# A change to a kernel

A Trainium2 kernel in raw Bass. Each change is traced through the code before it is run; then its result is given, and at the end why.

## The inputs

The reference program's inputs, by name, type and shape:

~~~text
x: float32 [4, 512, 256]
ctx_1024: float32 [4, 512, 256]
itok_BxS2_4_31999: int32 [4, 512]
ctxb_2048x64: float32 [4, 512, 64]
mask_1xS2_bf0: bool [1, 512]
L0_xattn_m_norm_w: float32 [256]
L0_xattn_in_proj_w: float32 [256, 1288]
L0_xattn_conv_w: float32 [768, 4]
L0_xattn_conv_b: float32 [768]
L0_xattn_dt_bias: float32 [8]
L0_xattn_A_log: float32 [8]
L0_xattn_D_skip: float32 [8]
L0_xattn_gnorm_w: float32 [512]
L0_xattn_out_proj_w: float32 [512, 256]
L0_xattn_ca_ln_w: float32 [256]
L0_xattn_ca_ln_b: float32 [256]
L0_xattn_Wq: float32 [256, 256]
L0_xattn_Wk: float32 [256, 256]
L0_xattn_Wv: float32 [256, 256]
L0_xattn_Wo: float32 [256, 256]
L1_xattn_W_q: float32 [256, 128]
L1_xattn_W_k: float32 [256, 128]
L1_xattn_W_v: float32 [256, 128]
L1_xattn_W_o: float32 [128, 256]
L1_xattn_w1: float32 [256, 256]
L1_xattn_b1: float32 [256]
L1_xattn_w2: float32 [256, 256]
L1_xattn_b2: float32 [256]
L2_xattn_q_norm_g: float32 [256]
L2_xattn_q_norm_b: float32 [256]
L2_xattn_kv_norm_g: float32 [256]
L2_xattn_kv_norm_b: float32 [256]
L2_xattn_Wq: float32 [256, 256]
L2_xattn_Wk: float32 [256, 256]
L2_xattn_Wv: float32 [256, 256]
L2_xattn_Wo: float32 [256, 256]
L2_xattn_bo: float32 [256]
L3_xattn_A: float32 [64, 64]
L3_xattn_Bmat: float32 [256, 64]
L3_xattn_Cmat: float32 [64, 256]
L3_xattn_W_in: float32 [256, 256]
L3_xattn_b_in: float32 [256]
L3_xattn_W_qkv: float32 [768, 256]
L3_xattn_b_qkv: float32 [768]
L3_xattn_W_o: float32 [256, 256]
L3_xattn_b_o: float32 [256]
L3_xattn_W_prog: float32 [256, 64]
L3_xattn_b_prog: float32 [256]
L3_xattn_g1: float32 [256]
L3_xattn_beta1: float32 [256]
L3_xattn_g2: float32 [256]
L3_xattn_beta2: float32 [256]
~~~

## The kernel

This version passes the check below. Parts that the changes do not touch are left out, as marked.

~~~python
from contextlib import ExitStack
import numpy as np
import concourse.bass as bass
from concourse import mybir
F32 = mybir.dt.float32
BF16 = mybir.dt.bfloat16
I32 = mybir.dt.int32
ALU = mybir.AluOpType
ACT = mybir.ActivationFunctionType
AX = mybir.AxisListType.X
P = 128
NB = 4
T = 512
D = 256
KD = D // P
# ... lines 16 to 21 stand in the diff
NST = 128
HM = 8
HP = DI // HM
XBC = DI + 2 * NST
XG = XBC // P
# ... lines 27 to 49 left out
QUADS = [(G, q) for G, (c, li, b) in enumerate(STAGES) for q in range(LAYERS[li].quads)]
NQ = len(QUADS)
TURN = NQ // NCH
FIRST_QUAD = [min(i for i, (g, _) in enumerate(QUADS) if g == G) for G in range(NS)]
OCTETS = [(G, w) for G, (c, li, b) in enumerate(STAGES) for w in range(LAYERS[li].quads // 2)]
OCTET_AT = {gw: o for o, gw in enumerate(OCTETS)}
# ... lines 56 to 66 left out
def pack_plan():
    sizes = [
        ("ident", P), ("neghalf", 1), ("inv512", 1),
        ("kvg2", KD), ("kvb2", KD), ("g31", KD), ("b31", KD), ("bk3", KD),
        ("mnorm", KD), ("gnorm", 4), ("convw", XG * CONV), ("convb", XG), ("dtb", HM), ("alog", HM), ("dskip", HM),
# ... lines 72 to 88 left out
PLAN, NPACK = pack_plan()
CUTS = [0] + [PLAN[name][0] for name in ("wk0", "wv0", "inw", "wq0")] + [NPACK]
def after_steps(li):
    step = dict(rd=0, rdT=1, on=2, wo=2, add=3)
# ... lines 93 to 95 left out
    step.update(xT=tp + 1, q=tp + 1, qT=tp + 2, u_hT=tp + 2, u_u=tp + 2, u_out=tp + 3)
# ... lines 97 to 101 left out
for _o, (_G, _w) in enumerate(OCTETS):
# ... lines 103 to 114 left out
def build(nc, x, ctx_in, probs, maskf, pack, kd, vd, out):
    with ExitStack() as stack:
# ... lines 117 to 119 left out
        def sem(name):
            if name not in sems:
                sems[name] = stack.enter_context(nc.semaphore(name))
            return sems[name]
        W = sb("W", [P, NPACK])
        def w(name, parts=None):
            a, n = PLAN[name]
            v = W[:, a:a + n]
            return v if parts is None else v.rearrange("p (k n) -> p k n", k=parts)
# ... lines 129 to 131 left out
        def wide(ap, n):
            return ap.unsqueeze(2).to_broadcast([P, ap.shape[1], n])
# ... lines 134 to 142 left out
        m_rows = sb("m_rows", [P, T], BF16)
# ... lines 144 to 147 left out
        negA = sb("negA", [P, HM])
# ... lines 149 to 154 left out
        arena = sb("arena", [P, 18944])
# ... lines 156 to 167 left out
        keep = UTraw[:, 12 * NT * HM:12 * NT * HM + T]
# ... lines 169 to 172 left out
        xc = [a1.take(XG * T).rearrange("p (g t) -> p g t", g=XG) for _ in range(NB)]
# ... lines 174 to 184 left out
        dts = UTraw[:, 0:12 * NT * HM].rearrange("p (i a h) -> p i a h", i=12, a=NT)
        Hst = SSraw[:, :].rearrange("p (b n) -> p b n", b=NB)
        a2 = Carve(arena[:, rest:17920])
        class Room:
            def __init__(self, at, seg, i):
                self.y, self.y2, self.xdt, self.zt, self.xr, self.xw, uT = (at.take(DI) for _ in range(7))
                self.uT = uT.rearrange("p (k n) -> p k n", k=4)
                self.seg = seg.rearrange("p (h n) -> p h n", h=HM)
                self.BG = sb(f"BG{i}", [P, 2, P])
                self.st = sb(f"stm{i}", [P, 4])
        seg0 = a2.take(HM * P)
        seg1 = a2.take(HM * P)
        rooms = [Room(Carve(W[:, PLAN["wk0"][0]:PLAN["wprog3"][0]]), seg0, 0), Room(a2, seg1, 1)]
        dAm = sb("dAm", [P, HM, P])
        dec = sb("dec", [P, 3, NT, HM])
# ... lines 200 to 216 left out
        ps = stack.enter_context(nc.psum_tensor("ps", [P, 8, 512], F32))
        bank = [[ps[:, 4 * s + i, :] for i in range(4)] for s in range(2)]
# ... lines 219 to 223 left out
        item = [ps[:, 6, :], ps[:, 7, :]]
        def item_of(k, j):
            b, at = divmod(k, NCH)
            return None if at == 0 else (b, 2 * (at - 1) + j)
        def number(bg):
            return bg[0] * XG + bg[1]
# ... lines 230 to 233 left out
        def first_bank(b):
            return bank[0][(b + 1) % NB]
# ... lines 236 to 248 left out
        def _(sp):
# ... lines 250 to 268 left out
            for k in range(NT):
                b, kt = divmod(k, NCH)
# ... lines 271 to 282 left out
            for G, (c, li, b) in enumerate(STAGES):
# ... lines 284 to 290 left out
            for i in range((NCH - 1) * NB):
                sp.wait_ge(sem("o_row"), i + 1)
                c, b = divmod(i, NB)
# ... lines 294 to 299 left out
        def _(pool):
# ... lines 301 to 304 left out
            pool.memset(ones_b[:, :], 1.0).then_inc(sem("zeroed"), 1)
            for i in range(NF):
                ins = pool.memset(xpad[i][:, 0:CONV - 1], 0.0)
            ins.then_inc(sem("zeroed"), 1)
# ... lines 309 to 316 left out
            def sum_probs():
                pool.wait_ge(sem("pb_in"), 16)
                nc.gpsimd.tensor_tensor(pbs, pb[:, :, 0, :], pb[:, :, 1, :], ALU.add).then_inc(sem("mod_pb"), 1)
                for i in range(2, NCH):
                    pool.wait_ge(sem("mod_pb"), i - 1)
                    nc.gpsimd.tensor_tensor(pbs, pbs, pb[:, :, i, :], ALU.add).then_inc(sem("mod_pb"), 1)
            def gate_root(k):
                t = rooms[k % 2].st
# ... lines 325 to 327 left out
                nc.gpsimd.tensor_scalar(t[:, 1:2], t[:, 0:1], 1.0 / DI, 4.0 * EPS, ALU.mult, ALU.add).then_inc(sem("m2_ve"), 1)
# ... lines 329 to 336 left out
            for k in range(NT):
                if k + 2 < NT:
                    c_root(k + 2)
                if k % NCH == NCH - 1 and k + 1 < NT:
# ... lines 341 to 349 stand in the diff
            pool.wait_ge(sem("m_soft"), 19)
            pool.wait_ge(sem("par1"), 16)
            masked_dA(0)
            for k in range(NT):
                if k + 1 < NT:
                    pool.wait_ge(sem("m_rows"), 2 * k + 1)
# ... lines 356 to 366 left out
            pool.memset(UT[:, 0, :], 0.0).then_inc(sem("zeroed"), 1)
# ... lines 368 to 383 left out
        def _(act):
# ... lines 385 to 397 left out
            def ctx_keys(k):
                X, s = side[k % 2], k % 2
                act.wait_ge(sem("c_proj"), 4 * k + 2)
                if k >= 2:
                    act.wait_ge(sem(f"c_st{s}"), 32 * (k // 2))
                nc.scalar.copy(KS[s][:, 3:5, :], X[2][:, 0:D].rearrange("p (g n) -> p g n", g=2))
                for g in range(2):
                    nc.scalar.activation(KS[s][:, 5 + g, :], X[2][:, D + g * P:D + (g + 1) * P],
                                         ACT.Identity, bias=col("bk3", g))
            def ctx_values(k):
                act.wait_ge(sem("c_proj"), 4 * k + 3)
                nc.scalar.copy(VS[k % 2][:, 0:384], side[k % 2][0][:, 0:384]).then_inc(sem("c_act"), 1)
            def keep_xT(b):
                act.wait_ge(sem("xt_tp"), 2 * b + 1)
                if b == 0:
                    act.wait_ge(sem("zeroed"), 2)
                nc.scalar.activation(XT[b][:, 0, :], item[0], ACT.Identity, scale=col("mnorm", 0)).then_inc(sem("xt_act"), 1)
            def keep_item(k, j):
                if item_of(k, j) is None:
                    return
                f = number(item_of(k, j))
                act.wait_ge(sem("m_in"), f + 1)
                if f >= NF:
                    act.wait_ge(sem("m_silu"), f - NF + 1)
                g = f % XG
                nc.scalar.copy(xpad[f % NF][:, CONV - 1:], item[j])
                nc.scalar.activation(acc[f % NF], item[j], ACT.Identity, bias=col("convb", g),
                                     scale=col("convw", g * CONV + CONV - 1)).then_inc(sem("m_fa"), 1)
            def silu(k, j):
                if item_of(k, j) is None:
                    return
                f = number(item_of(k, j))
                b, g = divmod(f, XG)
                act.wait_ge(sem("m_fc"), (f + 1) * (CONV - 1))
                if f == (NB - 1) * XG:
                    act.wait_ge(sem("mask_rows"), 16 * 12)
                nc.scalar.activation(xc[b][:, g, :], acc[f % NF], ACT.Silu).then_inc(sem("m_silu"), 1)
            ctx_ev(0)
            for k in range(NT):
                if k:
                    keep_item(k - 1, 1)
                if k + 1 < NT:
                    ctx_ev(k + 1)
# ... lines 441 to 460 stand in the diff
                act.wait_ge(sem("L0_xtp"), b + 1)
                for kk in range(KD):
                    ins = nc.scalar.activation(first_xT_of[b][:, kk, :], first_bank(b)[:, kk * P:(kk + 1) * P], ACT.Identity,
                                               bias=col("lnb0", kk), scale=col("lng0", kk))
                ins.then_inc(sem("L0_xT"), 1)
            def first_qT(b):
# ... lines 467 to 484 stand in the diff
                    elif k >= 2:
# ... lines 486 to 491 stand in the diff
                        act.wait_ge(sem("m_out"), k - 2)
                    nc.scalar.copy(rooms[(k - 1) % 2].uT.rearrange("p k n -> p (k n)"), bank[(k - 1) % 2][1]).then_inc(sem("m_uT"), 1)
                if k < NT:
                    act.wait_ge(sem("m_xr"), k + 1)
                    for h in range(HM):
# ... lines 497 to 503 stand in the diff
                        for b in FIRST_AT[NT - 2]:
                            first_xT(b)
                        for b in FIRST_AT[NT - 2]:
                            first_qT(b)
                    if k < FT:
                        act.wait_ge(sem("m_xdt"), k + 1)
                    for h in range(HM if k < FT else 0):
                        ins = nc.scalar.activation(r.xw[:, h * HP:(h + 1) * HP], r.xdt[:, h * HP:(h + 1) * HP], ACT.Identity,
                                                   scale=dec[:, 1, k, h:h + 1])
                    if k < FT:
                        ins.then_inc(sem("m_xw"), 1)
# ... lines 515 to 521 stand in the diff
                act.wait_ge(sem("m_utp"), NT)
                act.wait_ge(sem("m_out"), NT - 2)
                nc.scalar.copy(rooms[(NT - 1) % 2].uT.rearrange("p k n -> p (k n)"), bank[(NT - 1) % 2][1]).then_inc(sem("m_uT"), 1)
# ... lines 525 to 605 left out
            def weights_of(Q, a):
# ... lines 607 to 610 left out
                nc.scalar.activation(Pr[:, a, :], ps[:, a, :], ACT.Exp, bias=nmax[:, u % 32:u % 32 + 1],
# ... lines 612 to 667 left out
        def _(dve):
            def mask_parts():
                nc.vector.tensor_scalar(m_tmp[:, 0, :], m_row[:, :].bitcast(I32), -1e9, None, ALU.mult).then_inc(sem("mod_dve"), 1)
# ... lines 671 to 680 left out
            def mod_rows():
                dve.wait_ge(sem("mod_mm"), 2)
                nc.vector.tensor_tensor(cm[S3:, :], item[0][S3:S3 + NB, 0:D], w("bprog3")[S3:S3 + NB, :],
                                        ALU.add).then_inc(sem("mod_dve"), 1)
            own = dict(stats=0, sums=0)
            def norm_stats(kind, n, i, src):
# ... lines 687 to 691 left out
                nc.vector.tensor_scalar(st[i][:, 8:9], st[i][:, 7:8], EPS, None, ALU.add).then_inc(sem(f"{kind}_ve"), 1)
            def norm_rows(kind, n, i, src, dst):
                dve.wait_ge(sem(f"{kind}_rs"), n)
                nc.vector.tensor_scalar(dst, src, st[i][:, 6:7], st[i][:, 9:10], ALU.subtract,
                                        ALU.mult).then_inc(sem(f"{kind}_nrm"), 1)
# ... lines 697 to 703 left out
            def ctx_keys(k):
                X, s, kt = side[k % 2], k % 2, k % NCH
                dve.wait_ge(sem("c_proj"), 4 * k + 1)
                if k >= 2:
                    dve.wait_ge(sem(f"c_st{s}"), 32 * (k // 2))
                nc.vector.tensor_tensor(KS[s][:, 0:2, :], X[1][:, 0:256].rearrange("p (g n) -> p g n", g=2),
                                        keep[:, kt * P:(kt + 1) * P].unsqueeze(1).to_broadcast([P, 2, P]), ALU.mult)
                nc.vector.tensor_copy(KS[s][:, 2, :], X[1][:, 256:384]).then_inc(sem("c_keys"), 1)
            def ctx_values(k):
                X, s = side[k % 2], k % 2
                dve.wait_ge(sem("c_proj"), 4 * k + 4)
                nc.vector.tensor_copy(VS[s][:, 384:640], X[1][:, 0:256])
                dve.wait_ge(sem("c_act"), k + 1)
                if k == 0:
                    dve.wait_ge(sem("par_v"), 16)
                nc.vector.tensor_tensor(VS[s][:, 640:896], X[1][:, 256:512], w("bv3"), ALU.add).then_inc(sem("c_dve"), 1)
            def x_square(k):
                b, c = divmod(k, NCH)
# ... lines 722 to 725 left out
                nc.vector.tensor_tensor_reduce(out=NX[:, c, :], in0=RES[:, c * NB + b, :], in1=RES[:, c * NB + b, :],
                                               scale=1.0, scalar=0.0, op0=ALU.mult, op1=ALU.add,
                                               accum_out=stx[:, 0, b, c:c + 1]).then_inc(sem("x_ss"), 1)
                if c == NCH - 1:
                    dve.wait_ge(sem("x_ss"), k + 1)
                    nc.vector.tensor_scalar(stx[:, 1, b, :], stx[:, 0, b, :], 1.0 / D, EPS, ALU.mult,
                                            ALU.add).then_inc(sem("x_ve"), 1)
            def x_rows(b):
                dve.wait_ge(sem("x_rs"), b + 1)
                for c in range(NCH):
                    ins = nc.vector.tensor_scalar(NX[:, c, :], RES[:, c * NB + b, :], stx[:, 2, b, c:c + 1], None, ALU.mult)
                ins.then_inc(sem("x_nrm"), 1)
            def keep_xT(b):
                dve.wait_ge(sem("xt_tp"), 2 * b + 2)
                nc.vector.tensor_scalar(XT[b][:, 1, :], item[1], col("mnorm", 1), None, ALU.mult).then_inc(sem("xt_dve"), 1)
            def conv(k, j):
                if item_of(k, j) is None:
                    return
                f = number(item_of(k, j))
                g = f % XG
                dve.wait_ge(sem("m_fa"), f + 1)
                for i in range(CONV - 1):
                    if i:
                        dve.wait_ge(sem("m_fc"), f * (CONV - 1) + i)
                    nc.vector.scalar_tensor_tensor(acc[f % NF], xpad[f % NF][:, i:i + T], col("convw", g * CONV + i),
                                                   acc[f % NF], ALU.mult, ALU.add).then_inc(sem("m_fc"), 1)
            def out_weights():
                dve.wait_ge(sem("par1"), 16)
                for k in range(4):
                    ins = nc.vector.tensor_scalar(w("outw", 4)[:, k, :], w("outw", 4)[:, k, :], col("gnorm", k), None, ALU.mult)
                ins.then_inc(sem("weights"), 1)
            def late_weights():
                dve.wait_ge(sem("par_late"), 16)
                nc.vector.tensor_scalar(at2[0:S3, 0:S3], W[0:S3, PLAN["at3"][0]:PLAN["at3"][0] + S3], 0.5, None, ALU.mult)
                nc.vector.tensor_scalar(bq3[:, :], w("bq3"), L3.scale, None, ALU.mult)
                nc.vector.tensor_scalar(half16q[:, :], w("half16"), L1.scale, None, ALU.mult)
                nc.vector.tensor_copy(cm[0:S3, :], W[0:S3, PLAN["cmat3"][0]:PLAN["cmat3"][0] + D]).then_inc(sem("weights"), 1)
            d = lambda k: dts[:, k, :, :]
            def time_steps(b):
                dve.wait_ge(sem("m_dt0"), b + 1)
                ins = nc.vector.tensor_tensor(dts[:, 0, b::NB, :], item[0][:, 0:NCH * HM].rearrange("p (c h) -> p c h", c=NCH),
                                              w("dtb").unsqueeze(1).to_broadcast([P, NCH, HM]), ALU.add)
                ins.then_inc(sem("m_dt"), 1)
            def softplus_front():
                dve.wait_ge(sem("m_dt"), NB)
# ... lines 771 to 777 stand in the diff
                nc.vector.reciprocal(d(9), d(4)).then_inc(sem("m_soft"), 1)
                dve.wait_ge(sem("m_soft"), 5)
                nc.vector.tensor_tensor(d(5), d(3), d(9), ALU.mult).then_inc(sem("m_soft"), 1)
                dve.wait_ge(sem("m_soft"), 6)
# ... lines 782 to 790 stand in the diff
                nc.vector.scalar_tensor_tensor(d(10), d(8), 2.0, d(1), ALU.mult, ALU.add).then_inc(sem("m_soft"), 1)
                dve.wait_ge(sem("m_exp"), 2)
                nc.vector.tensor_scalar(negA[:, :], negA[:, :], -1.0, None, ALU.mult).then_inc(sem("m_exp"), 1)
                dve.wait_ge(sem("m_exp"), 3)
                dve.wait_ge(sem("m_soft"), 18)
                nc.vector.tensor_tensor(d(11), d(10), negA[:, :].unsqueeze(1).to_broadcast([P, NT, HM]),
                                        ALU.mult).then_inc(sem("m_soft"), 1)
# ... lines 798 to 802 left out
            nc.vector.tensor_scalar(keep, keep.bitcast(I32), -1.0, 1.0, ALU.mult, ALU.add)
# ... lines 804 to 806 left out
            dve.wait_ge(sem("zeroed"), 2)
            for k in range(NT):
                b, at = divmod(k, NCH)
                if k == NCH:
                    mod_rows()
                if at == 1:
# ... lines 813 to 819 stand in the diff
                    conv(k - 1, 1)
# ... lines 821 to 830 stand in the diff
                    x_rows(b + 1)
                else:
                    ctx_values(k)
                    if b + 1 < NB:
# ... lines 835 to 850 stand in the diff
                    late_weights()
                if k == NT - 1:
                    first_rows(0)
                    first_rows(1)
                if k < NT:
                    dve.wait_ge(sem("m_xr"), k + 1)
                    nc.vector.tensor_tensor(r.BG[:, 1, :], X[0][:, P:2 * P], w("tri_le"), ALU.mult).then_inc(sem("m_M"), 1)
                    dve.wait_ge(sem("m_M"), 2 * k + 1)
                    nc.vector.tensor_tensor(r.seg, r.seg, r.BG[:, 1, :].unsqueeze(1).to_broadcast([P, HM, P]),
                                            ALU.mult).then_inc(sem("m_M"), 1)
                    if 2 <= k < FT + 2:
                        dve.wait_ge(sem("m_H"), k - 1)
# ... lines 863 to 877 stand in the diff
                    nc.vector.scalar_tensor_tensor(RES[:, k - 1, :], bank[(k - 1) % 2][0][:, 0:D],
                                                   rooms[(k - 1) % 2].st[:, 2:3], RES[:, k - 1, :],
                                                   ALU.mult, ALU.add).then_inc(sem("m_x1"), 1)
                if k == NT - 1:
                    first_stats(2)
                    first_stats(3)
# ... lines 884 to 904 stand in the diff
            def last_sum():
                dve.wait_ge(sem("m2_rs"), NT)
                dve.wait_ge(sem("m_out"), NT)
                nc.vector.scalar_tensor_tensor(RES[:, NT - 1, :], X[0][:, 0:D], q.st[:, 2:3], RES[:, NT - 1, :],
                                               ALU.mult, ALU.add).then_inc(sem("m_x1"), 1)
# ... lines 910 to 917 left out
            def add(dst, src, other, name, n):
                nc.vector.tensor_tensor(dst, src, other, ALU.add).then_inc(sem(name), 1)
                dve.wait_ge(sem(name), n)
            def add_more(dst, src, other):
                own["sums"] += 1
                add(dst, src, other, "row_sum", own["sums"])
            def chain_of(o, b):
# ... lines 925 to 939 left out
                else:
                    nc.vector.tensor_copy(rdw.rearrange("p (h n) -> p h n", h=8), wide(rden[:, :], 32)).then_inc(sem("rdw"), 1)
# ... lines 942 to 944 left out
                if l.dh == 16:
                    nc.vector.tensor_tensor(oT[i][:, wq, :], ov[o % 2][:, 0:P], X[:, D:D + P], ALU.mult).then_inc(sem("on"), 1)
                else:
                    nc.vector.tensor_tensor(oT[i][:, 0:2, :].rearrange("p a n -> p (a n)"), ov[o % 2], X[:, D:],
                                            ALU.mult).then_inc(sem("on"), 1)
# ... lines 950 to 953 left out
                yield step["add"]
                dve.wait_ge(sem(f"{l.name}_op"), n)
                if li == 0:
                    add(row, res, X[:, D:2 * D], "x2", n)
                if li == 1:
                    add(row, row, X[:, D:2 * D], "x3", n)
# ... lines 960 to 966 left out
                if li == 2:
                    nc.vector.tensor_tensor(orows[i], X[:, D:2 * D], w("bo2"), ALU.add).then_inc(sem("L2_pre"), 1)
# ... lines 969 to 977 left out
            def silu_step(c, j):
                n = c * P + j
                dve.wait_ge(sem("r_th"), n + 1)
                nc.vector.scalar_tensor_tensor(R2[0:S3, j + 1, :], th3[:, :], 1.0, psR[0:S3, NB * j:NB * (j + 1)],
                                               ALU.add, ALU.mult).then_inc(sem("r_r"), 1)
                if j == P - 1:
# ... lines 984 to 986 left out
                    nc.vector.scalar_tensor_tensor(SS[0:S3, c * P:(c + 1) * P, :], R2[0:S3, 1:, :], 0.5,
                                                   UT[:, c * P + 1:(c + 1) * P + 1, :], ALU.mult, ALU.add
# ... lines 989 to 1001 left out
            def keep_odd_values(Q):
# ... lines 1003 to 1008 left out
                nc.vector.scalar_tensor_tensor(ov[o % 2][:, 0:P], psT[:, 0:P], col("half16", 1), ov[o % 2][:, 0:P], ALU.mult,
                                               ALU.add).then_inc(sem("u_cv"), 1)
# ... lines 1011 to 1043 left out
            nc.vector.tensor_scalar(R2[0:S3, 0, :], R2[0:S3, 0, :], 0.5, None, ALU.mult).then_inc(sem("e_half"), 1)
            for i in range((NCH - 1) * NB):
                dve.wait_ge(sem("o_mm"), (i | 1) + 1)
                nc.vector.tensor_tensor(RES[:, i, :], RES[:, i, :], early_out(i), ALU.add).then_inc(sem("o_row"), 1)
            dve.wait_ge(sem("e_r"), P)
            nc.vector.tensor_tensor(SS[0:S3, T - P:, :], R2[0:S3, 1:, :], UT[:, T - P + 1:, :], ALU.add).then_inc(sem("e_half"), 1)
            for b in range(NB):
                dve.wait_ge(sem("o_mm"), (NCH - 1) * NB + b + 1)
                row = RES[:, (NCH - 1) * NB + b, :]
                nc.vector.tensor_tensor(row, row, ps[:, b, 0:D], ALU.add).then_inc(sem("o_row"), 1)
        @block.tensor
        def _(pe):
            mm = nc.tensor.matmul
# ... lines 1057 to 1061 left out
            def proj_T(dst, wname, src, n):
                for g in range(n):
                    for kk in range(KD):
                        ins = mm(dst[:, g * P:(g + 1) * P], w(wname, KD)[:, kk, g * P:(g + 1) * P], src[:, kk, :],
                                 start=kk == 0, stop=kk == KD - 1)
                return ins
            def proj(dst, wname, src, n, parts=KD, at_col=0):
                for kk in range(parts):
                    ins = mm(dst, src[:, kk, :], w(wname, parts)[:, kk, at_col:at_col + n], start=kk == 0, stop=kk == parts - 1)
# ... lines 1071 to 1081 left out
            def ctx_keys(k):
                X, s = side[k % 2], k % 2
                pe.wait_ge(sem("c_ev"), k + 1)
                if k >= 2:
                    pe.wait_ge(sem("c_dve"), k - 1)
                if k == 0:
                    pe.wait_ge(sem("par_k"), 16)
                proj_T(X[1][:, 0:256], "wk0", cT[s][0], 2)
                proj_T(X[1][:, 256:384], "wk1", cT[s][0], 1).then_inc(sem("c_proj"), 1)
                proj_T(X[2][:, 0:256], "wk2", cT[s][1], 2)
                proj_T(X[2][:, 256:512], "wk3", cT[s][2], 2).then_inc(sem("c_proj"), 1)
            def ctx_values(k):
                X, s = side[k % 2], k % 2
                if k == 0:
                    pe.wait_ge(sem("par_v"), 16)
                proj(X[0][:, 0:256], "wv0", cT[s][0], 256)
                proj(X[0][:, 256:384], "wv1", cT[s][0], 128).then_inc(sem("c_proj"), 1)
                pe.wait_ge(sem("c_keys"), k + 1)
                proj(X[1][:, 0:256], "wv2", cT[s][1], 256)
                proj(X[1][:, 256:512], "wv3", cT[s][2], 256).then_inc(sem("c_proj"), 1)
            def items(k, j):
                b, at = divmod(k, NCH)
                if at == 0:
                    if k:
                        pe.wait_ge(sem("m_fa"), b * XG + j - 1)
                    if k == NCH and j == 0:
                        pe.wait_ge(sem("mod_dve"), 7)
                    pe.wait_ge(sem("x_nrm"), b + 1)
                    for c in range(NCH):
                        ins = nc.tensor.transpose(item[j][:, c * P:(c + 1) * P], NX[:, c, j * P:(j + 1) * P], ident)
                    ins.then_inc(sem("xt_tp"), 1)
                    return
                f = number(item_of(k, j))
                if at == 1:
                    pe.wait_ge(sem("xt_act"), b + 1)
                    if j or b == 0:
                        pe.wait_ge(sem("par1"), 16)
                    pe.wait_ge(sem("xt_dve"), b + 1)
                else:
                    pe.wait_ge(sem("m_fa"), f - 1)
                    if at == 2 and j == 0:
                        pe.wait_ge(sem("m_dt"), b + 1)
                    if k == 3 and j == 0:
                        pe.wait_ge(sem("mod_pmT"), 1)
                g = f % XG
                for kk in range(KD):
                    ins = mm(item[j], inw[:, kk, DI + g * P:DI + (g + 1) * P], XT[b][:, kk, :], start=kk == 0, stop=kk == KD - 1)
                ins.then_inc(sem("m_in"), 1)
            def time_steps(b):
                pe.wait_ge(sem("m_fa"), b * XG + 1)
                for c in range(NCH):
                    for kk in range(KD):
                        ins = mm(item[0][:, c * HM:(c + 1) * HM], XT[b][:, kk, c * P:(c + 1) * P], inw[:, kk, DI + XBC:],
                                 start=kk == 0, stop=kk == KD - 1)
                ins.then_inc(sem("m_dt0"), 1)
            ctx_turn(0)
# ... lines 1138 to 1147 stand in the diff
                    pe.wait_ge(sem("m_fa"), 3)
                    pe.wait_ge(sem("mod_pb"), NCH - 1)
                    for b in range(NB):
                        ins = mm(item[0][0:S3, b:b + 1], pbs[:, b, :], w("inv512"), start=True, stop=True)
                    ins.then_inc(sem("mod_mm"), 1)
                if k == 3:
                    pe.wait_ge(sem("m_fa"), 5)
                    a = PLAN["wprog3"][0]
# ... lines 1156 to 1166 stand in the diff
                pe.wait_ge(sem("pre_nrm"), b + 1)
                turn(first_bank(b)[:, 0:D], first_nrm[b], KD).then_inc(sem("L0_xtp"), 1)
            def first_q(b):
                pe.wait_ge(sem("L0_xT"), b + 1)
                proj_T(first_bank(b)[:, D:], "wq0", first_xT_of[b], L0.groups).then_inc(sem("L0_q"), 1)
# ... lines 1172 to 1177 stand in the diff
                part = slice(c * P, (c + 1) * P)
                xs = xc[b]
                if k < NT:
                    pe.wait_ge(sem("m_dAm"), k + 1)
                    if k >= 2:
                        pe.wait_ge(sem("m_uT"), k - 1)
                        pe.wait_ge(sem("m_x1"), k - 1)
                        pe.wait_ge(sem("m_H" if k < FT + 2 else "m_zs"), k - 1)
                    for i in range(2):
                        ins = mm(X[1 + i], w("tri_gt"), dAm[:, 4 * i:4 * i + 4, :].rearrange("p h n -> p (h n)"),
                                 start=True, stop=True)
                    ins.then_inc(sem("m_rows"), 1)
                    if k < NB:
# ... lines 1191 to 1202 stand in the diff
                if k < NT:
# ... lines 1204 to 1210 stand in the diff
                    pe.wait_ge(sem("m_xr"), k + 1)
                    for kk in range(KD):
                        ins = mm(X[3], XT[b][:, kk, part], inw[:, kk, 0:DI], start=kk == 0, stop=kk == KD - 1)
                    ins.then_inc(sem("m_z"), 1)
                if k:
                    pe.wait_ge(sem("m_uT"), k)
# ... lines 1217 to 1223 stand in the diff
                        first_q(b)
                    pe.wait_ge(sem("m_zs"), NT - 1)
                if k < NT:
                    pe.wait_ge(sem("m_M"), 2 * k + 2)
                    pe.wait_ge(sem("m_xdt"), k + 1)
                    for h in range(HM):
                        ins = mm(X[2][:, h * HP:(h + 1) * HP], r.seg[:, h, :], r.xdt[:, h * HP:(h + 1) * HP], start=True,
                                 stop=True)
                    ins.then_inc(sem("m_intra"), 1)
                    if k < FT:
                        pe.wait_ge(sem("m_xw"), k + 1)
                        pe.wait_ge(sem("m_zs"), k + 1)
                        mm(X[3], r.BG[:, 0, :], r.xw, start=True, stop=True).then_inc(sem("m_state"), 1)
            pe.wait_ge(sem("m_x1"), NT - 1)
            pe.wait_ge(sem("mask_rows"), 16 * 12)
            for b in FIRST_AT[NT - 1]:
                first_turn(b)
# ... lines 1241 to 1247 stand in the diff
                proj(bank[(NT - 1) % 2][0][:, 0:D], "outw", rooms[(NT - 1) % 2].uT, D, 4).then_inc(sem("m_out"), 1)
            def queries(kind, l, n, b, step, freed=None):
                i = b % 2
# ... lines 1251 to 1262 left out
            def chain_of(o, b):
# ... lines 1264 to 1271 left out
                elif G < 2:
                    pe.wait_ge(sem("L0_qT"), NB)
                else:
# ... lines 1275 to 1277 left out
                    elif p + 1 < NCH:
# ... lines 1279 to 1308 left out
                for kk in range(KD):
                    ins = mm(X[0:S3, 0:P], w("bmat3", KD)[:, kk, :], hT[i][:, kk, :], start=kk == 0, stop=kk == KD - 1)
                ins.then_inc(sem("u_u"), 1)
                if c + 1 < NCH:
# ... lines 1313 to 1319 stand in the diff
            def last_preload(part):
                a3 = PLAN["at3"][0]
                weight = W[0:S3, a3:a3 + S3]
                at = (NCH - 1) * P
                if part == 0:
                    pe.wait_ge(sem("r_last"), NCH - 1)
                    pe.wait_ge(sem("u_out"), NB * NCH - 1)
                    mm(psR[0:S3, :], weight, UT[:, at:at + P, :].rearrange("p t b -> p (t b)"),
                       start=True, stop=True, skip_group_check=True).then_inc(sem("e_pre"), 1)
                else:
                    pe.wait_ge(sem("u_out"), NB * NCH)
                    mm(psR[0:S3, NB:].rearrange("p (t b) -> p t b", b=NB)[:, :, NB - 1], weight, UT[:, at + 1:at + P, NB - 1],
                       start=False, stop=True, skip_group_check=True)
            def early_outs(h):
                for i in EARLY_OUT.get(h, ()):
                    c, b = divmod(i, NB)
# ... lines 1336 to 1340 left out
                    mm(early_out(i), SS[:, c * P:(c + 1) * P, b], cm[:, :], start=True, stop=True).then_inc(sem("o_mm"), 1)
            def state_step(c, j, by_32=False):
# ... lines 1343 to 1349 left out
                if by_32:
                    for r in range(0, S3, 32):
                        ins = mm(psR[r:r + 32, NB * j:NB * (j + 1)], at2[:, r:r + 32], R2[:, j, :], start=False, stop=True,
                                 skip_group_check=True)
                    ins.then_inc(sem("r_z"), 1)
                else:
                    mm(psR[:, NB * j:NB * (j + 1)], at2[:, :], R2[:, j, :], start=False, stop=True,
                       skip_group_check=True).then_inc(sem("r_z"), 1)
            def scores(Q):
# ... lines 1359 to 1369 left out
                for g in range(4):
                    rows = slice(32 * g, 32 * g + 32)
                    ins = mm(ps[:, g, :], qT[b][rows, q, :], Ks[G % 4][rows, l.key_group(q), :], start=True, stop=l is not L0)
                if l is L0:
                    for g in range(4):
                        rows = slice(32 * g, 32 * g + 3)
                        ins = mm(ps[:, g, :], ones_b[rows, :], m_rows[rows, :], start=False, stop=True)
# ... lines 1377 to 1387 left out
            def values(Q):
# ... lines 1389 to 1395 left out
                for kt in range(NCH):
                    for g in range(4):
                        first = l.key_group(q) * P + 32 * g
                        ins = mm(psT[32 * g:32 * g + 32, 0:P], Vs[G % 4][:, kt, first:first + 32],
# ... lines 1400 to 1437 left out
            for j in range(P):
                if j:
                    pe.wait_ge(sem("e_r"), j)
                mm(psR[0:S3, NB * j:NB * (j + 1)], W[0:S3, a3:a3 + S3], R2[0:S3, j, :], start=False, stop=True,
# ... lines 1442 to 1444 left out
            for b in range(NB):
                mm(ps[:, b, 0:D], SS[:, T - P:, b], cm[:, :], start=True, stop=True).then_inc(sem("o_mm"), 1)
def kernel(**inputs):
# ... lines 1448 to 1500 left out
    for name, (first, n) in PLAN.items():
# ... lines 1502 to 1517 left out
~~~

## The check

Each version is built for the chip and then run in the instruction-level simulator with its race detector on. The run must end, and the outputs must be finite and agree with the reference within bounds. A version can fail by a data race, a semaphore race, a deadlock, NaN or inf, wrong values, a read of memory that it has not written, or a refusal by the build. The simulator fills memory that was never written with NaN and refuses most reads of bytes that still belong to an earlier tile. The race detector takes semaphore waits and drains, with what follows from them, as order. Queue order serves between TensorE's matmuls and transposes, except in the row-tile case below; on another engine it does not order a compute instruction's write after an earlier compute instruction's read, whatever the distance. It also counts as data races, when nothing orders them, two engines on one PSUM bank and 32-partition quadrant, reads included; two matmuls from different row tiles of one tiling mode into one bank and quadrant; and two Pool instructions in which different Q7 cores both read or both write the same 16 partitions, the cores being counted from each operand's start partition. A wait on an engine's compute instruction covers its earlier compute instructions. Most reads of SBUF or PSUM bytes last written under another tensor's name are refused, padding included.

## Change 1, to the kernel above

~~~diff
--- before.py
+++ after.py
@@ -16,6 +16,8 @@
 NCH = T // P
 NT = NB * NCH
 FT = (NCH - 1) * NB
+Z_AT = [2 * k - min(k, NB) for k in range(NT + 1)]
+Y_AT = [4 * k - 2 * min(k, NB) for k in range(NT + 1)]
 FIRST_AT = {NT - 2: (0, 1), NT - 1: (2, 3)}
 EPS = 1e-5
 DI = 512
@@ -341,9 +343,6 @@
                     x_root(k // NCH + 1)
                 if k == 0:
                     sum_probs()
-                if k == 4:
-                    pool.wait_ge(sem("mod_mm"), 1)
-                    pool.memset(Hst[:, :, :], 0.0).then_inc(sem("zeroed"), 1)
             def masked_dA(k):
                 nc.gpsimd.tensor_tensor(dAm[:, :, :], w("tri_le").unsqueeze(1).to_broadcast([P, HM, P]),
                                         wide(dts[:, 11, k, :], P), ALU.mult).then_inc(sem("m_dAm"), 1)
@@ -441,20 +440,23 @@
                 if k == 3:
                     act.wait_ge(sem("mod_mm"), 1)
                     nc.scalar.copy(pmT[:, :], item[0][0:S3, 0:NB]).then_inc(sem("mod_pmT"), 1)
-                if k:
-                    silu(k - 1, 0)
-                ctx_keys(k)
-                if k % NCH == 0:
-                    keep_xT(k // NCH)
-                keep_item(k, 0)
-                if k:
-                    silu(k - 1, 1)
-                ctx_values(k)
                 if k == NT - 2:
                     act.wait_ge(sem("m_soft"), 3)
                     nc.scalar.activation(dts[:, 3, :, :], dts[:, 2, :, :], ACT.Exp).then_inc(sem("m_exp"), 1)
                     nc.scalar.activation(negA[:, :], w("alog"), ACT.Exp).then_inc(sem("m_exp"), 1)
-            keep_item(NT - 1, 1)
+                if k:
+                    silu(k - 1, 0)
+                if k == NT - 1:
+                    keep_item(k, 0)
+                    keep_item(k, 1)
+                ctx_keys(k)
+                if k % NCH == 0:
+                    keep_xT(k // NCH)
+                if k < NT - 1:
+                    keep_item(k, 0)
+                if k:
+                    silu(k - 1, 1)
+                ctx_values(k)
             silu(NT - 1, 0)
             silu(NT - 1, 1)
             def first_xT(b):
@@ -467,18 +469,22 @@
                 act.wait_ge(sem("L0_q"), b + 1)
                 nc.scalar.activation(qT[b][:, 0:L0.quads, :].rearrange("p q n -> p (q n)"), first_bank(b)[:, D:2 * D], ACT.Copy,
                                      scale=L0.scale).then_inc(sem("L0_qT"), 1)
-            act.wait_ge(sem("m_decs"), 1)
-            nc.scalar.activation(dec[:, :, :, :].rearrange("p g k n -> p (g k n)"), bank[0][0][:, 0:3 * NT * HM],
-                                 ACT.Exp).then_inc(sem("m_dec"), 1)
+            def decays():
+                act.wait_ge(sem("m_decs"), 1)
+                nc.scalar.activation(dec[:, :, :, :].rearrange("p g k n -> p (g k n)"), item[0][:, 0:3 * NT * HM],
+                                     ACT.Exp).then_inc(sem("m_dec"), 1)
             for k in range(NT):
                 r, X = rooms[k % 2], bank[k % 2]
-                if k < NT:
+                def intra_weights():
                     act.wait_ge(sem("m_rows"), 2 * k + 1)
                     if k >= 2:
                         act.wait_ge(sem("m_intra"), k - 1)
                     for i in range(2):
                         ins = nc.scalar.activation(r.seg[:, 4 * i:4 * i + 4, :].rearrange("p g n -> p (g n)"), X[1 + i], ACT.Exp)
                     ins.then_inc(sem("m_E"), 1)
+                if k < NT:
+                    if k:
+                        intra_weights()
                     act.wait_ge(sem("m_rows"), 2 * k + 2)
                     if 2 <= k < FT + 2:
                         act.wait_ge(sem("m_state"), k - 1)
@@ -486,6 +492,9 @@
                         act.wait_ge(sem("m_intra"), k - 1)
                     nc.scalar.copy(r.BG[:, 0, :], X[0][:, 0:NST])
                     nc.scalar.copy(r.xr, X[3]).then_inc(sem("m_xr"), 1)
+                    if k == 0:
+                        intra_weights()
+                        decays()
                 if k:
                     act.wait_ge(sem("m_utp"), k)
                     if k >= 3:
@@ -497,7 +506,7 @@
                         ins = nc.scalar.activation(r.y2[:, h * HP:(h + 1) * HP], r.xr[:, h * HP:(h + 1) * HP], ACT.Identity,
                                                    scale=col("dskip", h))
                     ins.then_inc(sem("m_xD"), 1)
-                    act.wait_ge(sem("m_z"), 2 * k + 2)
+                    act.wait_ge(sem("m_z"), Z_AT[k + 1])
                     nc.scalar.activation(r.zt, X[3], ACT.Tanh, scale=0.5).then_inc(sem("m_zt"), 1)
                     if k == NT - 1:
                         act.wait_ge(sem("par_late"), 16)
@@ -515,7 +524,7 @@
                     if k == NT - 1:
                         for b in FIRST_AT[k]:
                             first_xT(b)
-                    act.wait_ge(sem("m_y"), 4 * k + 4)
+                    act.wait_ge(sem("m_y"), Y_AT[k + 1])
                     nc.scalar.activation(r.y2, r.y, ACT.Square, accum_out=r.st[:, 0:1]).then_inc(sem("m2_ss"), 1)
             act.wait_ge(sem("weights"), 2)
             def keep_last_uT():
@@ -771,7 +780,7 @@
                 nc.vector.tensor_scalar(d(1), d(0), 0.0, None, ALU.max).then_inc(sem("m_soft"), 2)
                 dve.wait_ge(sem("m_soft"), 2)
                 nc.vector.scalar_tensor_tensor(d(2), d(1), -2.0, d(0), ALU.mult, ALU.add).then_inc(sem("m_soft"), 1)
-            def softplus():
+            def softplus_series():
                 dve.wait_ge(sem("m_exp"), 1)
                 nc.vector.tensor_scalar(d(4), d(3), 2.0, None, ALU.add).then_inc(sem("m_soft"), 1)
                 dve.wait_ge(sem("m_soft"), 4)
@@ -782,9 +791,13 @@
                 nc.vector.tensor_tensor(d(6), d(5), d(5), ALU.mult).then_inc(sem("m_soft"), 1)
                 dve.wait_ge(sem("m_soft"), 7)
                 nc.vector.tensor_scalar(d(7), d(6), 1.0 / 19, None, ALU.mult).then_inc(sem("m_soft"), 1)
-                for n, q in enumerate((17, 15, 13, 11, 9, 7, 5, 3)):
+                series(0, 4)
+            def series(a, b):
+                for n, q in tuple(enumerate((17, 15, 13, 11, 9, 7, 5, 3)))[a:b]:
                     dve.wait_ge(sem("m_soft"), n + 8)
                     nc.vector.scalar_tensor_tensor(d(7), d(7), 1.0 / q, d(6), ALU.add, ALU.mult).then_inc(sem("m_soft"), 1)
+            def softplus():
+                series(4, 8)
                 dve.wait_ge(sem("m_soft"), 16)
                 nc.vector.scalar_tensor_tensor(d(8), d(7), 1.0, d(5), ALU.add, ALU.mult).then_inc(sem("m_soft"), 1)
                 dve.wait_ge(sem("m_soft"), 17)
@@ -813,7 +826,10 @@
                     keep_xT(b)
                 if at == 2:
                     time_steps(b)
-                ctx_keys(k)
+                if k == NT - 2:
+                    softplus_front()
+                if k < NT - 1:
+                    ctx_keys(k)
                 if k + 2 < NT:
                     ctx_norm(k + 2)
                 if k:
@@ -821,10 +837,13 @@
                 if k == 3:
                     mask_parts()
                 if k == NT - 2:
-                    softplus_front()
+                    softplus_series()
                 if k == NT - 1:
                     softplus()
+                    ctx_keys(k)
                 conv(k, 0)
+                if k == NT - 1:
+                    conv(k, 1)
                 if at == NCH - 1 and b + 1 < NB:
                     x_square(NCH * (b + 1) + at)
                     ctx_values(k)
@@ -835,16 +854,13 @@
                         x_square(NCH * (b + 1) + at)
                 if k == NT // 2:
                     out_weights()
-            conv(NT - 1, 1)
-            dve.wait_ge(sem("zeroed"), 3)
-            dve.wait_ge(sem("m_dec"), 1)
             def first_stats(b):
                 norm_stats("pre", b + 1, b % 2, RES[:, b, :])
             def first_rows(b):
                 norm_rows("pre", b + 1, b % 2, RES[:, b, :], first_nrm[b])
             hv = lambda a: a.rearrange("p (h n) -> p h n", h=HM)
             for k in range(NT):
-                r, X, b = rooms[k % 2], bank[k % 2], k % NB
+                r, X, (c, b) = rooms[k % 2], bank[k % 2], divmod(k, NB)
                 if k == 1:
                     dve.wait_ge(sem("m_silu"), NB * XG)
                 if k == NT // 2:
@@ -863,15 +879,19 @@
                     elif k >= 2:
                         dve.wait_ge(sem("m_intra"), k - 1)
                     nc.vector.tensor_tensor(hv(r.xdt), hv(r.xr), wide(dts[:, 10, k, :], HP), ALU.mult).then_inc(sem("m_xdt"), 1)
-                    dve.wait_ge(sem("m_z"), 2 * k + 1)
                     if k >= 2:
                         dve.wait_ge(sem("m_utp"), k - 1)
-                    nc.vector.tensor_tensor(hv(r.y), hv(X[1]), wide(dec[:, 0, k, :], HP), ALU.mult).then_inc(sem("m_y"), 1)
+                    if c:
+                        if k == NB:
+                            dve.wait_ge(sem("m_dec"), 1)
+                        dve.wait_ge(sem("m_z"), Z_AT[k] + 1)
+                        nc.vector.tensor_tensor(hv(r.y), hv(X[1]), wide(dec[:, 0, k, :], HP), ALU.mult).then_inc(sem("m_y"), 1)
                     dve.wait_ge(sem("m_zt"), k + 1)
                     nc.vector.scalar_tensor_tensor(r.zt, r.zt, 1.0, X[3], ALU.add, ALU.mult).then_inc(sem("m_zs"), 1)
-                    dve.wait_ge(sem("m_y"), 4 * k + 1)
                     dve.wait_ge(sem("m_xD"), k + 1)
-                    nc.vector.tensor_tensor(r.y, r.y, r.y2, ALU.add).then_inc(sem("m_y"), 1)
+                    if c:
+                        dve.wait_ge(sem("m_y"), Y_AT[k] + 1)
+                        nc.vector.tensor_tensor(r.y, r.y, r.y2, ALU.add).then_inc(sem("m_y"), 1)
                 if k:
                     dve.wait_ge(sem("m2_rs"), k)
                     dve.wait_ge(sem("m_out"), k)
@@ -884,21 +904,25 @@
                     first_rows(2)
                     first_rows(3)
                 if k < NT:
-                    dve.wait_ge(sem("m_y"), 4 * k + 2)
+                    if c:
+                        dve.wait_ge(sem("m_y"), Y_AT[k] + 2)
                     dve.wait_ge(sem("m_intra"), k + 1)
-                    nc.vector.tensor_tensor(r.y, r.y, X[2], ALU.add).then_inc(sem("m_y"), 1)
-                    dve.wait_ge(sem("m_y"), 4 * k + 3)
+                    nc.vector.tensor_tensor(r.y, r.y if c else r.y2, X[2], ALU.add).then_inc(sem("m_y"), 1)
+                    dve.wait_ge(sem("m_y"), Y_AT[k + 1] - 1)
                     dve.wait_ge(sem("m_zs"), k + 1)
                     nc.vector.tensor_tensor(r.y, r.y, r.zt, ALU.mult).then_inc(sem("m_y"), 1)
-                    if k < FT:
+                    if 0 < c < NCH - 1:
                         dve.wait_ge(sem("m_xw"), k + 1)
                         nc.vector.tensor_tensor(hv(r.xdt), hv(Hst[:, b, :]), wide(dec[:, 2, k, :], HP), ALU.mult).then_inc(sem("m_Hd"), 1)
                     if k == NT - 2:
                         first_stats(0)
                     if k == NT - 2:
                         first_stats(1)
-                    if k < FT:
-                        dve.wait_ge(sem("m_Hd"), k + 1)
+                    if c == 0:
+                        dve.wait_ge(sem("m_state"), k + 1)
+                        nc.vector.tensor_copy(Hst[:, b, :], X[3]).then_inc(sem("m_H"), 1)
+                    elif k < FT:
+                        dve.wait_ge(sem("m_Hd"), k - NB + 1)
                         dve.wait_ge(sem("m_state"), k + 1)
                         nc.vector.tensor_tensor(Hst[:, b, :], r.xdt, X[3], ALU.add).then_inc(sem("m_H"), 1)
             q, X = rooms[(NT - 1) % 2], bank[(NT - 1) % 2]
@@ -1138,10 +1162,15 @@
             for k in range(NT):
                 if k + 1 < NT:
                     ctx_turn(k + 1)
+                if k == NT - 1:
+                    items(k, 0)
+                    items(k, 1)
                 ctx_keys(k)
-                items(k, 0)
+                if k < NT - 1:
+                    items(k, 0)
                 ctx_values(k)
-                items(k, 1)
+                if k < NT - 1:
+                    items(k, 1)
                 if k % NCH == 1:
                     time_steps(k // NCH)
                 if k == 2:
@@ -1156,11 +1185,11 @@
                     mm(item[0][S3:S3 + NB, 0:D], pmT[:, :], W[0:S3, a:a + D], start=True, stop=True).then_inc(sem("mod_mm"), 1)
             pe.wait_ge(sem("c_act"), NT)
             pe.wait_ge(sem("c_dve"), NT - 1)
-            pe.wait_ge(sem("zeroed"), 3)
+            pe.wait_ge(sem("m_fa"), NB * XG - 1)
             pe.wait_ge(sem("weights"), 1)
             pe.wait_ge(sem("m_soft"), 19)
             for q, name in enumerate(("tri_le", "tri_gt", "ones")):
-                ins = mm(bank[0][0][:, q * NT * HM:(q + 1) * NT * HM], w(name), dts[:, 11, :, :].rearrange("p a h -> p (a h)"),
+                ins = mm(item[0][:, q * NT * HM:(q + 1) * NT * HM], w(name), dts[:, 11, :, :].rearrange("p a h -> p (a h)"),
                          start=True, stop=True)
             ins.then_inc(sem("m_decs"), 1)
             def first_turn(b):
@@ -1172,6 +1201,7 @@
             for k in range(NT):
                 r, X = rooms[k % 2], bank[k % 2]
                 if k == 1:
+                    pe.wait_ge(sem("m_dec"), 1)
                     pe.wait_ge(sem("c_dve"), NT)
                     pe.wait_ge(sem("m_fa"), NB * XG)
                 c, b = divmod(min(k, NT - 1), NB)
@@ -1191,12 +1221,10 @@
                         pe.wait_ge(sem("m_silu"), XG * (k + 1))
                     for g in range(4):
                         nc.tensor.transpose(X[3][:, g * P:(g + 1) * P], xs[:, g, part], ident)
-                    if k == 0:
-                        pe.wait_ge(sem("m_dec"), 1)
                     nc.tensor.transpose(X[0][:, 0:P], xs[:, 4, part], ident)
                     mm(X[0][:, P:2 * P], xs[:, 4, part], xs[:, 5, part], start=True, stop=True).then_inc(sem("m_rows"), 1)
                 def turn_last_rows():
-                    pe.wait_ge(sem("m_y"), 4 * k)
+                    pe.wait_ge(sem("m_y"), Y_AT[k])
                     turn(bank[(k - 1) % 2][1], rooms[(k - 1) % 2].y, 4).then_inc(sem("m_utp"), 1)
                 if 0 < k <= FT:
                     turn_last_rows()
@@ -1204,7 +1232,7 @@
                     pe.wait_ge(sem("m_E"), k + 1)
                     if c:
                         pe.wait_ge(sem("m_H"), k - NB + 1)
-                    mm(X[1], xs[:, 5, part], Hst[:, b, :], start=True, stop=True).then_inc(sem("m_z"), 1)
+                        mm(X[1], xs[:, 5, part], Hst[:, b, :], start=True, stop=True).then_inc(sem("m_z"), 1)
                 if k > FT:
                     turn_last_rows()
                 if k < NT:
@@ -1217,7 +1245,7 @@
                     proj(bank[(k - 1) % 2][0][:, 0:D], "outw", rooms[(k - 1) % 2].uT, D, 4).then_inc(sem("m_out"), 1)
                 if k == NT - 1:
                     pe.wait_ge(sem("weights"), 2)
-                    pe.wait_ge(sem("m_y"), 4 * (NT - 2) + 3)
+                    pe.wait_ge(sem("m_y"), Y_AT[NT - 1] - 1)
                     for b in FIRST_AT[NT - 2]:
                         first_turn(b)
                     for b in FIRST_AT[NT - 2]:
@@ -1241,7 +1269,7 @@
             for b in FIRST_AT[NT - 1]:
                 first_q(b)
             def last_turn():
-                pe.wait_ge(sem("m_y"), 4 * NT)
+                pe.wait_ge(sem("m_y"), Y_AT[NT])
                 turn(bank[(NT - 1) % 2][1], rooms[(NT - 1) % 2].y, 4).then_inc(sem("m_utp"), 1)
             def last_out():
                 pe.wait_ge(sem("m_uT"), NT)
@@ -1313,7 +1341,7 @@
                     yield from queries("pre", L0, n + NB, b, next_steps(NEXT, 7), ("u_out", n))
             def preload(c):
                 a3 = PLAN["at3"][0]
-                pe.wait_ge(sem("zeroed"), 4)
+                pe.wait_ge(sem("zeroed"), 3)
                 pe.wait_ge(sem("u_out"), NB * (c + 1))
                 mm(psR, W[0:S3, a3:a3 + P], UT[:, c * P:(c + 1) * P, :].rearrange("p t b -> p (t b)"),
                    start=True, stop=True, skip_group_check=True)
~~~

### Trace

1. The hunks, in order.
- Z_AT and Y_AT are new count tables.
- Pool: the Hst memset and its `zeroed` increment go.
- ACT ctx loop: the Exp pair moves earlier at k=14, and both keep_items move earlier at k=15.
- ACT main loop: the decay Exp reads item[0] (ps bank 6) and becomes `decays()`. The seg Exp becomes `intra_weights()`. At k=0 both run after the BG/xr copies.
- ACT: waits on m_z and m_y use the tables.
- DVE ctx loop: softplus is split, and ctx_keys(15) and conv(15,1) move.
- DVE before the main loop: waits zeroed 3 and m_dec 1 go.
- DVE main loop: the inter-chunk part of y runs only for c>0, m_dec is waited at k=4, and Hst is filled by a copy when c=0.
- PE: items(15,·) move earlier, decs go to item[0], and the m_dec wait moves to k=1. The X[1] matmul with Hst runs only for c>0, turns use Y_AT, and preload waits zeroed 3.

2. Counts of m_z. PE adds one per k for c=0 and two for c>0. Z_AT = 0,1,2,3,4,6,8,...,28. At k=4 the Hst product makes 5 = Z_AT[4]+1 and z makes 6 = Z_AT[5]. At k=15 they are 27 and 28. This closes.

3. Counts of m_y. For c=0 there are two increments and for c>0 four. Y_AT = 0,2,4,6,8,12,...,56. At k=0 the sum gives 1 = Y_AT[1]-1 and the product gives 2. At k=4: 9, 10, 11, 12, waited as +1, +2, Y_AT[5]-1 and Y_AT[5]. At k=15 the last is 56. This closes.

4. Hst without the memset. Is every block written before it is read? For k=0..3 `tensor_copy(Hst[:, b, :], X[3])` writes all 512 columns after m_state k+1. PE first reads block 0 at k=4 after `m_H >= 1`. DVE reads it in the Hd product at k=4 after its own wait `m_H >= 3`. m_Hd runs 1..8 over k=4..11 and is waited as k-NB+1. The old memset waited for mod_mm 1; the PE matmul that gives m_state comes after that mod_mm work and after PE's wait on mod_pb, so old pb/pbs readers are covered. This closes.

5. xdt reuse at k=2. The removed m_xw wait for c=0 could expose ACT's xw read. DVE waits `m_H >= 1`. That increment followed m_state 1, and PE waited m_xw 1 before that matmul. This closes.

6. `zeroed`. The printed increments are ones_b 1, xpad 2 and UT now 3. Preload waits 3. It matches among the printed lines.

7. ctx loop, k=14 and k=15. DVE's softplus_front needs m_dt 4. time_steps(3) is issued just before it, and PE's m_dt0 comes from k=13. ACT then passes m_soft 3 and frees softplus_series. At k=15, PE items(15,1) has f=23 and waits m_fa 22, given by ACT's keep_item(14,1), which is first in that trip. ACT's keep_item(15,1) waits `m_silu >= 24-NF` when only silu up to f=20 (count 21) is issued. That needs NF of at least 3, and the value of NF is left out. It is not decided here.

8. Decs in item[0]. PE waits m_fa 23, so f=22 has been read from bank 6. bank[1][2] is the same bank and is first rewritten at k=1, after PE's `m_dec >= 1`. ACT reaches decays after m_rows 2 and 1, both issued at k=0. No cycle there.

9. ACT at k=0, the moved Exp. The new order is: wait m_rows 2, copy BG[:,0], copy xr with m_xr to 1, then `intra_weights()` writing r.seg in two halves with m_E to 1, then decays. For k>0 the seg Exp still precedes m_xr. Who relied on that order? DVE has:
`dve.wait_ge(sem("m_xr"), k + 1)`
`nc.vector.tensor_tensor(r.BG[:, 1, :], X[0][:, P:2 * P], ...)`, m_M
`dve.wait_ge(sem("m_M"), 2 * k + 1)`
`nc.vector.tensor_tensor(r.seg, r.seg, r.BG[:, 1, :]...)`.
These lines are contiguous and contain no m_E wait. Formerly m_xr covered the earlier seg Exp on ACT, as a wait on a compute instruction covers its engine's earlier compute instructions. At k=0, m_xr 1 now comes before seg is written.

10. Could another wait supply the order at k=0? The DVE waits before the loop on zeroed and m_dec are removed; the old m_dec did not follow this Exp either. m_M 1 is DVE's own. The m_silu, late-weight and first_rows branches in the loop do not apply to k=0. PE's `m_E >= 1` guards PE only, and DVE has consumed nothing from PE after it. So DVE reads and rewrites r.seg (seg0, 1024 columns) while ACT writes it. The Trainium skill's architecture page says engines run in parallel and order only through semaphores. The suspicion stands as a data race on SBUF.

11. Timing of that race. After m_xr, DVE does one 128-column product; ACT does two 512-column Exps. By the Trainium skill's ScalarE page an ACTIVATE costs about 186 ns + 0.833 ns per element, so roughly 1.2 µs for both. DVE reaches seg well before the second half is written, so the overlap is real. Stale contents of seg0 would also be used.

12. dec at k=0. ACT writes dec in decays and then reads `scale=dec[:, 1, k, h:h + 1]` for xw. Formerly DVE's m_dec wait preceded m_xdt, which ACT waits on. Now DVE waits m_dec only at k=4 and PE only at k=1, so nothing ACT waits on at k=0 before that read follows m_dec. ACT's read after its own write is unfenced. The Trainium skill's VectorE page warns of a stale scale operand on such same-engine reads without a wait, measured there for adjacent instructions. This is a second, weaker fault, later in the trip.

13. y at c=0. `r.y2 + X[2]` follows m_xD k+1 and m_intra k+1. ACT's Square rewrites y2 after Y_AT[k+1], which follows DVE's own wait on the sum. X[1] at c=0 is rewritten by the turn after PE's m_E wait. Both close.

14. Weighing. The counts, the Hst copy and the bank move hold. The unguarded seg product at k=0 exists on every schedule, since no semaphore path joins ACT's Exp to DVE's read and write. The dec read comes after it. A stall from NF cannot be read off the printed lines. The forecast is a data race between ACT and DVE on rooms[0].seg in the first trip.

Verdict before the run: it fails with a data race (chance of passing: 4 in 100).

### Result

The version failed with a data race.

~~~text
RaceCondition: Single-core race (core 0)
READ(arena) without proper synchronization with prior op WRITE(arena) which is Activation instruction #227, but this READ is only synchronized with Activation instructions through #226.
Prior Instruction I-1034 : ACT Activation wait:S[m_rows]>=1 out=[dt.float32@arena_set+12288:[[18944, 128], [1, 512]]] in=[dt.float32@ps_set+512:[[4096, 128], [1, 512]], 0, 1, 0] func=ActivationFunctionType.Exp 
Current Instruction I-7263 : DVE TensorTensor wait:S[m_M]>=1 out=[dt.float32@arena_set+12288:[[18944, 128], [1, 1024]]] in=[dt.float32@arena_set+12288:[[18944, 128], [1, 1024]], dt.float32@BG0_set+128:[[256, 128], [0, 8], [1, 128]]] op=AluOpType.mult  update:S[m_M]++1
~~~

## Trying a fix

Steps 9 and 10 found it: ACT #227 is the first seg Exp (`m_rows`, arena+12288); DVE's `m_M` product is ordered only through #226, the `m_xr` copy. DVE must wait for `m_E`. Step 12's `dec` read needs ACT's own `m_dec` wait, so both are added.

~~~diff
--- before.py
+++ after.py
@@ -516,4 +516,6 @@
                             first_qT(b)
                     if k < FT:
+                        if k == 0:
+                            act.wait_ge(sem("m_dec"), 1)
                         act.wait_ge(sem("m_xdt"), k + 1)
                     for h in range(HM if k < FT else 0):
@@ -873,4 +875,5 @@
                     nc.vector.tensor_tensor(r.BG[:, 1, :], X[0][:, P:2 * P], w("tri_le"), ALU.mult).then_inc(sem("m_M"), 1)
                     dve.wait_ge(sem("m_M"), 2 * k + 1)
+                    dve.wait_ge(sem("m_E"), k + 1)
                     nc.vector.tensor_tensor(r.seg, r.seg, r.BG[:, 1, :].unsqueeze(1).to_broadcast([P, HM, P]),
                                             ALU.mult).then_inc(sem("m_M"), 1)
~~~

`m_E` reaches `k + 1` after both halves of seg are written, and ACT's path to it at k=0 needs only `m_rows`, so no cycle arises. The `m_dec` wait is for an increment ACT issued earlier in the same trip. No count changes. The remaining risk is a fault hidden behind the first, in left-out aliases of the arena or in the new bank 6 use; the printed waits appear to cover both. Chance of passing: 85 in 100.

The patched version passed the check.

The pass confirms that `m_E` orders both halves of the seg Exp before DVE's product; the patched version was not run on a chip. The patch cures the fault and keeps the k=0 order of the change. For k>0 the `m_E` wait adds no order, since the Exp still precedes `m_xr`. It gives up only the unsafe overlap. The `m_dec` wait was not tested alone, so that hunk is not proven necessary by a run.

## Why change 1 failed

The check's text gives the rule that a wait on an engine's compute instruction covers its earlier compute instructions. It does not cover one issued later, as the message shows: the read is ordered only through #226, and the Exp is #227. Before the change the Exp stood ahead of the `m_xr` copy in every trip, so DVE's `m_xr` wait protected `r.seg` without an `m_E` wait.

A chip would likely be harmed (not run): by the two engines' lengths in step 11, DVE could multiply old bytes, and ACT could later overwrite the products unmasked.

The trace in hindsight. Steps 9 and 10 decided it. The recounts agree: `Z_AT` ends at 28, `Y_AT` at 56, and `m_Hd` runs 1 to 8.

Step 7 left `NF` open, as a left-out value: 24-NF against 21 silu counts needs `NF` of at least 3. The patched version passed with those lines unchanged, which rules out a hang there. It also clears the `Hst` copy and the move to `item[0]` in the check. Step 12's unfenced `dec` read is absent from the patched version, which adds the `m_dec` wait. No message shows that fault alone.

To carry over. When a producer is moved behind an increment on its own engine, even for one trip, list every consumer that relied on that increment to cover it, and check that each is still ordered after the producer, by a wait on its own semaphore, by a wait on a later compute instruction of the same engine, by an explicit drain of that engine with what follows from it, or by a chain of waits that follows from one of these.
